# Pacing the later embedding gathers on the GpSimd queue with filler memsets

A Trainium2 kernel in raw Bass, reviewed for correctness before it was run.

## The reference

~~~python
import numpy as np
import jax
import jax.numpy as jnp
def _softmax(x, axis=-1):
    return jax.nn.softmax(x, axis=axis)
def _gelu(x):
    return jax.nn.gelu(x, approximate=True)
def _silu(x):
    return jax.nn.silu(x)
def _sigmoid(x):
    return jax.nn.sigmoid(x)
def _layernorm(x, axis=-1, eps=1e-05):
    m = jnp.mean(x, axis=axis, keepdims=True)
    v = jnp.var(x, axis=axis, keepdims=True)
    return (x - m) / jnp.sqrt(v + eps)
def _scatter_add(tgt, idx, src, axis=0):
    return tgt.at[idx].add(src)
def _segment_sum(src, seg, n):
    return jax.ops.segment_sum(src, seg, n)
kernel_name = 'mk_dlrm_tower_d1_rec_r8_ae8f63'
def setup_inputs(seed: int=0):
    np.random.seed(seed)
    _w = jnp.asarray
    def _rec_inputs():
        import jax
        import jax.numpy as jnp
        _tk = jax.random.key(seed)
        dense_ctx = jax.random.normal(jax.random.fold_in(_tk, 190), (512, 16), jnp.float32)
        ids = jnp.stack([jax.random.randint(jax.random.fold_in(_tk, 200 + f), (512,), 0, v, jnp.int32) for f, v in enumerate([1000, 125000, 12500, 1000, 12500, 1250, 1000, 12500, 1250, 1000, 1250, 1250, 12500, 12500, 1000, 12500, 1250, 1000, 1250, 12500, 1000, 1000, 12500, 1000, 1000, 1000, 1000])], axis=1)
        tbl_0 = 0.05 * jax.random.normal(jax.random.fold_in(_tk, 500 + 0), (1000, 128), jnp.float32)
        tbl_1 = 0.05 * jax.random.normal(jax.random.fold_in(_tk, 500 + 1), (125000, 128), jnp.float32)
        tbl_2 = 0.05 * jax.random.normal(jax.random.fold_in(_tk, 500 + 2), (12500, 128), jnp.float32)
        tbl_3 = 0.05 * jax.random.normal(jax.random.fold_in(_tk, 500 + 3), (1000, 128), jnp.float32)
        tbl_4 = 0.05 * jax.random.normal(jax.random.fold_in(_tk, 500 + 4), (12500, 128), jnp.float32)
        tbl_5 = 0.05 * jax.random.normal(jax.random.fold_in(_tk, 500 + 5), (1250, 128), jnp.float32)
        tbl_6 = 0.05 * jax.random.normal(jax.random.fold_in(_tk, 500 + 6), (1000, 128), jnp.float32)
        tbl_7 = 0.05 * jax.random.normal(jax.random.fold_in(_tk, 500 + 7), (12500, 128), jnp.float32)
        tbl_8 = 0.05 * jax.random.normal(jax.random.fold_in(_tk, 500 + 8), (1250, 128), jnp.float32)
        tbl_9 = 0.05 * jax.random.normal(jax.random.fold_in(_tk, 500 + 9), (1000, 128), jnp.float32)
        tbl_10 = 0.05 * jax.random.normal(jax.random.fold_in(_tk, 500 + 10), (1250, 128), jnp.float32)
        tbl_11 = 0.05 * jax.random.normal(jax.random.fold_in(_tk, 500 + 11), (1250, 128), jnp.float32)
        tbl_12 = 0.05 * jax.random.normal(jax.random.fold_in(_tk, 500 + 12), (12500, 128), jnp.float32)
        tbl_13 = 0.05 * jax.random.normal(jax.random.fold_in(_tk, 500 + 13), (12500, 128), jnp.float32)
        tbl_14 = 0.05 * jax.random.normal(jax.random.fold_in(_tk, 500 + 14), (1000, 128), jnp.float32)
        tbl_15 = 0.05 * jax.random.normal(jax.random.fold_in(_tk, 500 + 15), (12500, 128), jnp.float32)
        tbl_16 = 0.05 * jax.random.normal(jax.random.fold_in(_tk, 500 + 16), (1250, 128), jnp.float32)
        tbl_17 = 0.05 * jax.random.normal(jax.random.fold_in(_tk, 500 + 17), (1000, 128), jnp.float32)
        tbl_18 = 0.05 * jax.random.normal(jax.random.fold_in(_tk, 500 + 18), (1250, 128), jnp.float32)
        tbl_19 = 0.05 * jax.random.normal(jax.random.fold_in(_tk, 500 + 19), (12500, 128), jnp.float32)
        tbl_20 = 0.05 * jax.random.normal(jax.random.fold_in(_tk, 500 + 20), (1000, 128), jnp.float32)
        tbl_21 = 0.05 * jax.random.normal(jax.random.fold_in(_tk, 500 + 21), (1000, 128), jnp.float32)
        tbl_22 = 0.05 * jax.random.normal(jax.random.fold_in(_tk, 500 + 22), (12500, 128), jnp.float32)
        tbl_23 = 0.05 * jax.random.normal(jax.random.fold_in(_tk, 500 + 23), (1000, 128), jnp.float32)
        tbl_24 = 0.05 * jax.random.normal(jax.random.fold_in(_tk, 500 + 24), (1000, 128), jnp.float32)
        tbl_25 = 0.05 * jax.random.normal(jax.random.fold_in(_tk, 500 + 25), (1000, 128), jnp.float32)
        tbl_26 = 0.05 * jax.random.normal(jax.random.fold_in(_tk, 500 + 26), (1000, 128), jnp.float32)
        _rk = jax.random.fold_in(_tk, 7)
        W_top1 = 0.0521996 * jax.random.normal(jax.random.fold_in(_tk, 801), (367, 512), jnp.float32)
        W_top2 = 0.0441942 * jax.random.normal(jax.random.fold_in(_tk, 802), (512, 256), jnp.float32)
        W_top3 = 0.0625 * jax.random.normal(jax.random.fold_in(_tk, 803), (256, 1), jnp.float32)
        b_top1 = jnp.zeros((512,), jnp.float32)
        b_top2 = jnp.zeros((256,), jnp.float32)
        return (dense_ctx, ids, tbl_0, tbl_1, tbl_2, tbl_3, tbl_4, tbl_5, tbl_6, tbl_7, tbl_8, tbl_9, tbl_10, tbl_11, tbl_12, tbl_13, tbl_14, tbl_15, tbl_16, tbl_17, tbl_18, tbl_19, tbl_20, tbl_21, tbl_22, tbl_23, tbl_24, tbl_25, tbl_26, W_top1, b_top1, W_top2, b_top2, W_top3)
    dense_ctx, ids, tbl_0, tbl_1, tbl_2, tbl_3, tbl_4, tbl_5, tbl_6, tbl_7, tbl_8, tbl_9, tbl_10, tbl_11, tbl_12, tbl_13, tbl_14, tbl_15, tbl_16, tbl_17, tbl_18, tbl_19, tbl_20, tbl_21, tbl_22, tbl_23, tbl_24, tbl_25, tbl_26, W_top1, b_top1, W_top2, b_top2, W_top3 = _rec_inputs()
    def _L0_rec_setup():
        import jax, jax.numpy as jnp
        import numpy as np
        B, F, D = (2048, 27, 128)
        _TRIL_I, _TRIL_J = np.tril_indices(F, k=-1)
        key = jax.random.key(seed)
        features = jax.random.normal(key, (B, F, D), dtype=jnp.float32)
        return {'features': features}
    _L0_rec_all = _L0_rec_setup()
    _L0_rec_in = {k: v for k, v in _L0_rec_all.items() if k in ()}
    del _L0_rec_all
    return {'dense_ctx': dense_ctx, 'ids': ids, 'tbl_0': tbl_0, 'tbl_1': tbl_1, 'tbl_2': tbl_2, 'tbl_3': tbl_3, 'tbl_4': tbl_4, 'tbl_5': tbl_5, 'tbl_6': tbl_6, 'tbl_7': tbl_7, 'tbl_8': tbl_8, 'tbl_9': tbl_9, 'tbl_10': tbl_10, 'tbl_11': tbl_11, 'tbl_12': tbl_12, 'tbl_13': tbl_13, 'tbl_14': tbl_14, 'tbl_15': tbl_15, 'tbl_16': tbl_16, 'tbl_17': tbl_17, 'tbl_18': tbl_18, 'tbl_19': tbl_19, 'tbl_20': tbl_20, 'tbl_21': tbl_21, 'tbl_22': tbl_22, 'tbl_23': tbl_23, 'tbl_24': tbl_24, 'tbl_25': tbl_25, 'tbl_26': tbl_26, 'W_top1': W_top1, 'b_top1': b_top1, 'W_top2': W_top2, 'b_top2': b_top2, 'W_top3': W_top3}
def reference(dense_ctx, ids, tbl_0, tbl_1, tbl_2, tbl_3, tbl_4, tbl_5, tbl_6, tbl_7, tbl_8, tbl_9, tbl_10, tbl_11, tbl_12, tbl_13, tbl_14, tbl_15, tbl_16, tbl_17, tbl_18, tbl_19, tbl_20, tbl_21, tbl_22, tbl_23, tbl_24, tbl_25, tbl_26, W_top1, b_top1, W_top2, b_top2, W_top3):
    import jax
    import jax.numpy as jnp
    def _L0_rec_ref(features):
        import jax, jax.numpy as jnp
        import numpy as np
        B, F, D = (2048, 27, 128)
        _TRIL_I, _TRIL_J = np.tril_indices(F, k=-1)
        xactions = jnp.einsum('bfd,bgd->bfg', features, features)
        activations = xactions[:, _TRIL_I, _TRIL_J]
        return activations
    e = jnp.stack([tbl_0[ids[:, 0]], tbl_1[ids[:, 1]], tbl_2[ids[:, 2]], tbl_3[ids[:, 3]], tbl_4[ids[:, 4]], tbl_5[ids[:, 5]], tbl_6[ids[:, 6]], tbl_7[ids[:, 7]], tbl_8[ids[:, 8]], tbl_9[ids[:, 9]], tbl_10[ids[:, 10]], tbl_11[ids[:, 11]], tbl_12[ids[:, 12]], tbl_13[ids[:, 13]], tbl_14[ids[:, 14]], tbl_15[ids[:, 15]], tbl_16[ids[:, 16]], tbl_17[ids[:, 17]], tbl_18[ids[:, 18]], tbl_19[ids[:, 19]], tbl_20[ids[:, 20]], tbl_21[ids[:, 21]], tbl_22[ids[:, 22]], tbl_23[ids[:, 23]], tbl_24[ids[:, 24]], tbl_25[ids[:, 25]], tbl_26[ids[:, 26]]], axis=1)
    z = _L0_rec_ref(e)
    z = z.reshape(z.shape[0], -1)
    h = jnp.concatenate([z, dense_ctx], axis=1)
    h = jnp.maximum(h @ W_top1 + b_top1, 0.0)
    h = jnp.maximum(h @ W_top2 + b_top2, 0.0)
    y = h @ W_top3
    return y
_drawn_inputs = setup_inputs
def setup_inputs(seed=0):
    import zlib
    import numpy as np
    out = dict(_drawn_inputs(seed))
    spreads = {'b_top1': (0.0, 0.1), 'b_top2': (0.0, 0.1)}
    factors = {}
    for name, (base, spread) in spreads.items():
        noise = np.random.default_rng([zlib.crc32(name.encode()), seed]).standard_normal(out[name].shape)
        drawn = base * np.exp(spread * noise) if base else spread * noise
        out[name] = jnp.asarray(drawn.astype(out[name].dtype))
    for name, factor in factors.items():
        out[name] = (out[name] * factor).astype(out[name].dtype)
    return out
~~~

## The kernel before

This version passed the check below.

~~~python
from contextlib import ExitStack
import concourse.bass as bass
from concourse import mybir
F32 = mybir.dt.float32
F32R = mybir.dt.float32r
F16 = mybir.dt.float16
I32 = mybir.dt.int32
U32 = mybir.dt.uint32
ALU = mybir.AluOpType
ACT = mybir.ActivationFunctionType
P = 128
DMA = 16
FEATURES = 27
D = 128
LOOKED = [0, 3, 6, 9, 14, 17, 20, 21, 23, 24, 25, 26]
GATHERED = [[1, 2, 4, 5], [7, 8, 10, 11], [12, 13, 15, 16], [18, 19, 22]]
FEATURE_AT = [*LOOKED, *(f for group in GATHERED for f in group)]
CHUNKS = 8
VOCAB = P * CHUNKS
N_LOOK = len(LOOKED)
N_GATHER = FEATURES - N_LOOK
GROUPS = len(GATHERED)
TILES = 4
TURNS = TILES * GROUPS
RING = 2
HIGHS = 3
FIRST_ONEHOTS = 5
ROWS = 3
COMPARED = CHUNKS - 1
ONEHOTS = 10
SIDE = FEATURES - 1
SLOTS = 32
WEIGHTS = SLOTS + SIDE
QUARTERS = 4
STEPS = 8
G_RING = 3
PARTS = [(0, 2), (2, 3), (3, 4)]
WIDEST = 2 * P
def pair_of(i):
    return i * (i - 1) // 2
def turned_by_dve(n):
    return n >= 3 * GROUPS and n % 2 == 0
def turned_before(n, dve):
    return sum(turned_by_dve(x) == dve for x in range(n))
def build(nc, dense_ctx, ids_rows, ids_look, tbl_look, tables, W_top1, b_top1, W_top2, b_top2, W_top3, y):
    batch, n_dense = dense_ctx.shape
    n_in, n_h1 = W_top1.shape
    n_h2 = W_top2.shape[1]
    pairs = pair_of(FEATURES)
    k1 = [(k, min(P, n_in - k)) for k in range(0, n_in, P)]
    m1, m2 = n_h1 // P, n_h2 // P
    half1 = m1 // 2
    parts = [(a * P, b * P) for a, b in PARTS]
    assert n_in == pairs + n_dense and m2 == 2 and m1 == 4 and batch == TILES * P
    with ExitStack() as ctx:
        def sb(name, shape, dt=F32):
            return ctx.enter_context(nc.sbuf_tensor(name, shape, dt))
        def ps(name, shape):
            return ctx.enter_context(nc.psum_tensor(name, shape, F32))
        def sem(name):
            return ctx.enter_context(nc.semaphore(name))
        ident = sb("ident", [P, P])
        vocab_col = sb("vocab_col", [P, CHUNKS], I32)
        vocab = sb("vocab", [P, CHUNKS])
        ids_all = sb("ids_all", [P, TILES, FEATURES], I32)
        early = sb("early", [P, N_LOOK * CHUNKS * D])
        ids_row = sb("ids_row", [P, ROWS, batch], I32)
        high = sb("high", [P, HIGHS, CHUNKS, D], F32R)
        low = sb("low", [P, RING, CHUNKS, D], F32R)
        onehot = sb("onehot", [P, ONEHOTS, batch], F32R)
        distance = sb("distance", [P, batch], F16)
        X = sb("X", [P, 2, N_GATHER, D])
        ET = sb("ET", [P, batch, SLOTS])
        Z = sb("Z", [P, TILES, len(k1) * P])
        ZT = sb("ZT", [P, len(k1), batch])
        h1T = sb("h1T", [P, m1, WIDEST])
        h2T = sb("h2T", [P, m2, WIDEST])
        w1 = sb("w1", [P, len(k1), n_h1])
        w2 = sb("w2", [P, m1, n_h2])
        w3 = sb("w3", [P, m2])
        b1 = sb("b1", [P, m1])
        b2 = sb("b2", [P, m2])
        y_sb = sb("y_sb", [1, batch])
        ps_l = [ps(f"ps_l{i}", [P, 512]) for i in range(2)]
        ps_i = [ps(f"ps_i{i}", [P, 512]) for i in range(2)]
        ps_x = [ps(f"ps_x{i}", [P, 4, P]) for i in range(2)]
        ps_g = [ps(f"ps_g{i}", [P, 512]) for i in range(2)]
        tbl = early[:, 0:N_LOOK * CHUNKS * D].rearrange("v (f c d) -> v f c d", f=N_LOOK, c=CHUNKS)
        G = early[0:SIDE, 0:G_RING * SIDE * P].rearrange("j (t i p) -> j t i p", t=G_RING, i=SIDE)
        ident_zero, ident_ready = sem("ident_zero"), sem("ident_ready")
        numbered, vocab_ready = sem("numbered"), sem("vocab_ready")
        ids_in, row_in = sem("ids_in"), [sem(f"row_in{b}") for b in range(ROWS)]
        high_ready, low_ready = sem("high_ready"), sem("low_ready")
        tbl_in = [sem(f"tbl_in{f}") for f in range(N_LOOK)]
        onehot_ready, distance_ready, onehot_act = sem("onehot_ready"), sem("distance_ready"), sem("onehot_act")
        chunk_done, et_l = sem("chunk_done"), sem("et_l")
        edge_ready = sem("edge_ready")
        x_in = [[sem(f"x_in{b}{g}") for g in range(GROUPS)] for b in range(2)]
        turned = sem("turned")
        et_x_dve, et_x_act = sem("et_x_dve"), sem("et_x_act")
        dense_in, w1_in, w2_in, small_in = sem("dense_in"), sem("w1_in"), sem("w2_in"), sem("small_in")
        dots, g_dve, g_act = sem("dots"), sem("g_dve"), sem("g_act")
        z_laid, z_kept, z_turned, zt_kept = sem("z_laid"), sem("z_kept"), sem("z_turned"), sem("zt_kept")
        h1_done, h1_dve, h1_act = sem("h1_done"), sem("h1_dve"), sem("h1_act")
        h2_done, h2_dve, h2_act = sem("h2_done"), sem("h2_dve"), sem("h2_act")
        y_done, y_kept, y_out = sem("y_done"), sem("y_kept"), sem("y_out")
        block = ctx.enter_context(nc.Block())
        @block.sync
        def _(sp):
            def load_row(f):
                if f >= ROWS:
                    sp.wait_ge(onehot_ready, (f - ROWS + 1) * COMPARED)
                    sp.wait_ge(onehot_act, f - ROWS + 1)
                sp.dma_start(ids_row[:, f % ROWS, :], ids_look[f:f + 1, :].to_broadcast([P, batch])).then_inc(row_in[f % ROWS], DMA)
            def load_table(f):
                sp.dma_start(tbl[:, f, :, :].rearrange("v c d -> v (c d)"), tbl_look[f, :, :]).then_inc(tbl_in[f], DMA)
            sp.dma_start(ids_all[:, :, :], ids_rows.rearrange("(t p) f -> p t f", t=TILES)).then_inc(ids_in, DMA)
            load_table(0)
            load_table(1)
            load_row(2)
            load_table(2)
            for f in range(3, N_LOOK):
                load_row(f)
                load_table(f)
            sp.dma_start(Z[:, :, pairs:n_in], dense_ctx.rearrange("(t p) c -> p t c", t=TILES)).then_inc(dense_in, DMA)
            for c, (k, kn) in enumerate(k1):
                sp.dma_start(w1[0:kn, c, :], W_top1[k:k + kn, :]).then_inc(w1_in, DMA)
            sp.dma_start(w2[:, :, :], W_top2.rearrange("(c p) n -> p c n", p=P)).then_inc(w2_in, DMA)
            with nc.allow_non_contiguous_dma(reason="biases and W_top3, one value per partition"):
                sp.dma_start(b1[:, :], b_top1.rearrange("(m p) -> p m", p=P)).then_inc(small_in, DMA)
                sp.dma_start(b2[:, :], b_top2.rearrange("(m p) -> p m", p=P)).then_inc(small_in, DMA)
                sp.dma_start(w3[:, :], W_top3.rearrange("(m p) o -> p (m o)", p=P)).then_inc(small_in, DMA)
            sp.wait_ge(y_kept, len(PARTS))
            sp.dma_start(y.rearrange("b o -> o b"), y_sb[:, :]).then_inc(y_out, DMA)
            sp.wait_ge(y_out, DMA)
        @block.gpsimd
        def _(pool):
            pool.memset(ident[:, :], 0.0).then_inc(ident_zero, 1)
            pool.iota(vocab_col[:, :], pattern=[[1, CHUNKS]], base=0, channel_multiplier=CHUNKS).then_inc(numbered, 1)
            pool.wait_ge(ident_zero, 1)
            pool.affine_select(out=ident[:, :], in_=ident[:, :], compare_op=ALU.not_equal, fill=1.0,
                               base=0, pattern=[[-1, P]], channel_multiplier=1).then_inc(ident_ready, 1)
            pool.wait_ge(ids_in, DMA)
            for t in range(TILES):
                at = 0
                for g, group in enumerate(GATHERED):
                    if t >= 2:
                        pool.wait_ge(turned, (t - 2) * GROUPS + g + 1)
                    for f in group:
                        pool.indirect_dma_start(
                            out=X[:, t % 2, at, :], out_offset=None, in_=tables[f][:, :],
                            in_offset=bass.IndirectOffsetOnAxis(ap=ids_all[:, t, f:f + 1].bitcast(U32), axis=0),
                        ).then_inc(x_in[t % 2][g], DMA)
                        at += 1
        @block.tensor
        def _(pe):
            def look_up(f):
                pe.wait_ge(high_ready, f + 1)
                pe.wait_ge(low_ready, f + 1)
                if f >= 2:
                    pe.wait_ge(et_l, f - 1)
                for c in range(CHUNKS):
                    at = f * CHUNKS + c
                    if c < COMPARED:
                        pe.wait_ge(onehot_ready, f * COMPARED + c + 1)
                    else:
                        pe.wait_ge(onehot_act, f + 1)
                    pe.matmul(ps_l[f % 2][:, 0:batch], high[:, f % HIGHS, c, :], onehot[:, at % ONEHOTS, :],
                              start=(c == 0), stop=False)
                    pe.matmul(ps_l[f % 2][:, 0:batch], low[:, f % RING, c, :], onehot[:, at % ONEHOTS, :],
                              start=False, stop=(c == CHUNKS - 1)).then_inc(chunk_done, 1)
            def turn(n):
                t, g = divmod(n, GROUPS)
                size = len(GATHERED[g])
                at = sum(len(x) for x in GATHERED[:g])
                pe.wait_ge(x_in[t % 2][g], (t // 2 + 1) * DMA * size)
                if n >= 2:
                    if turned_by_dve(n - 2):
                        pe.wait_ge(et_x_dve, turned_before(n - 1, True))
                    else:
                        pe.wait_ge(et_x_act, turned_before(n - 1, False))
                for x in range(size):
                    last = pe.transpose(ps_x[n % 2][:, x, :], X[:, t % 2, at + x, :], ident[:, :])
                last.then_inc(turned, 1)
            def products(t, r):
                e = t * QUARTERS + r
                if r == 0:
                    if t == 0:
                        pe.wait_ge(et_l, N_LOOK)
                        pe.wait_ge(edge_ready, 2)
                    if turned_before((t + 1) * GROUPS, True):
                        pe.wait_ge(et_x_dve, turned_before((t + 1) * GROUPS, True))
                    pe.wait_ge(et_x_act, turned_before((t + 1) * GROUPS, False))
                if e >= 2:
                    pe.wait_ge(g_dve, 2 * (e - 1))
                    pe.wait_ge(g_act, 2 * (e - 1))
                for n in range(STEPS):
                    for h in range(2):
                        first = t * P + 64 * h + 2 * (r * STEPS + n)
                        two = ET[:, first:first + 2, :]
                        last = pe.matmul(ps_g[e % 2][64 * h:64 * h + WEIGHTS, n * 2 * SIDE:(n + 1) * 2 * SIDE],
                                         two.rearrange("d s f -> d (s f)")[:, 0:WEIGHTS], two[:, :, 1:FEATURES],
                                         start=True, stop=True)
                last.then_inc(dots, 1)
            def lay(t):
                pe.wait_ge(g_dve, 2 * QUARTERS * (t + 1))
                pe.wait_ge(g_act, 2 * QUARTERS * (t + 1))
                if t:
                    pe.wait_ge(z_kept, t)
                for i in range(1, FEATURES):
                    last = pe.transpose(ps_i[0][:, pair_of(i):pair_of(i + 1)], G[0:i, t % G_RING, i - 1, :],
                                        ident[0:i, 0:i])
                last.then_inc(z_laid, 1)
            def turn_z(t):
                pe.wait_ge(z_kept, t + 1)
                if t == 0:
                    pe.wait_ge(dense_in, DMA)
                else:
                    pe.wait_ge(zt_kept, t)
                for c, (k, kn) in enumerate(k1):
                    last = pe.transpose(ps_i[1][:, c * P:(c + 1) * P], Z[:, t, k:k + P], ident[:, :])
                last.then_inc(z_turned, 1)
            def first_layer(n):
                start, end = parts[n]
                w = end - start
                pe.wait_ge(zt_kept, end // P)
                if n == 0:
                    pe.wait_ge(w1_in, len(k1) * DMA)
                else:
                    pe.wait_ge(h2_act, n)
                for m in range(m1):
                    if n and m == half1:
                        pe.wait_ge(y_kept, n)
                    for c, (k, kn) in enumerate(k1):
                        last = pe.matmul(ps_l[m // half1][:, (m % half1) * w:(m % half1 + 1) * w],
                                         w1[0:kn, c, m * P:(m + 1) * P], ZT[0:kn, c, start:end],
                                         start=(c == 0), stop=(c == len(k1) - 1))
                    if m % half1 == half1 - 1:
                        last.then_inc(h1_done, 1)
            def second_layer(n):
                start, end = parts[n]
                w = end - start
                if n == 0:
                    pe.wait_ge(w2_in, DMA)
                pe.wait_ge(h1_act, (n + 1) * half1)
                for m in range(m2):
                    for c in range(m1):
                        if m == 0 and c == half1:
                            pe.wait_ge(h1_dve, (n + 1) * half1)
                        last = pe.matmul(ps_l[m][:, 0:w], w2[:, c, m * P:(m + 1) * P], h1T[:, c, 0:w],
                                         start=(c == 0), stop=(c == m1 - 1))
                    last.then_inc(h2_done, 1)
            def third_layer(n):
                start, end = parts[n]
                w = end - start
                if n == 0:
                    pe.wait_ge(small_in, 3 * DMA)
                pe.wait_ge(h2_act, n + 1)
                pe.wait_ge(h2_dve, n + 1)
                for c in range(m2):
                    last = pe.matmul(ps_l[1][0:1, WIDEST:WIDEST + w], w3[:, c:c + 1], h2T[:, c, 0:w],
                                     start=(c == 0), stop=(c == m2 - 1))
                last.then_inc(y_done, 1)
            look_up(0)
            pe.wait_ge(ident_ready, 1)
            turn(0)
            look_up(1)
            look_up(2)
            turn(1)
            look_up(3)
            turn(2)
            look_up(4)
            turn(3)
            look_up(5)
            look_up(6)
            turn(4)
            look_up(7)
            turn(5)
            look_up(8)
            turn(6)
            look_up(9)
            turn(7)
            look_up(10)
            look_up(11)
            turn(8)
            products(0, 0)
            products(0, 1)
            products(0, 2)
            products(0, 3)
            products(1, 0)
            lay(0)
            products(1, 1)
            turn_z(0)
            products(1, 2)
            turn(9)
            products(1, 3)
            turn(10)
            lay(1)
            turn_z(1)
            first_layer(0)
            turn(11)
            second_layer(0)
            turn(12)
            products(2, 0)
            products(2, 1)
            third_layer(0)
            products(2, 2)
            turn(13)
            products(2, 3)
            lay(2)
            turn(14)
            turn_z(2)
            first_layer(1)
            turn(15)
            products(3, 0)
            products(3, 1)
            second_layer(1)
            products(3, 2)
            products(3, 3)
            third_layer(1)
            lay(3)
            turn_z(3)
            first_layer(2)
            second_layer(2)
            third_layer(2)
        def et_part(n):
            t, g = divmod(n, GROUPS)
            size = len(GATHERED[g])
            at = N_LOOK + sum(len(x) for x in GATHERED[:g])
            return ET[:, t * P:(t + 1) * P, at:at + size], ps_x[n % 2][:, 0:size, :].rearrange("d f p -> d p f")
        def g_part(t, r, q):
            first = 32 * q + r * STEPS
            bank = ps_g[(t * QUARTERS + r) % 2][32 * q:32 * q + SIDE, 0:STEPS * 2 * SIDE]
            bank = bank.rearrange("j (p s i) -> j s i p", s=2, i=SIDE)
            return G[:, t % G_RING, :, first:first + STEPS], bank[:, q % 2, :, :]
        @block.vector
        def _(dve):
            def subtract(f):
                dve.wait_ge(high_ready, f + 1)
                if f >= RING:
                    dve.wait_ge(chunk_done, (f - RING + 1) * CHUNKS)
                dve.tensor_tensor(low[:, f % RING, :, :].rearrange("v c d -> v (c d)"),
                                  tbl[:, f, :, :].rearrange("v c d -> v (c d)"),
                                  high[:, f % HIGHS, :, :].rearrange("v c d -> v (c d)").bitcast(F32),
                                  ALU.subtract).then_inc(low_ready, 1)
            def make_onehot(f, first, end):
                dve.wait_ge(row_in[f % ROWS], (f // ROWS + 1) * DMA)
                for c in range(first, end):
                    at = f * CHUNKS + c
                    if at >= ONEHOTS:
                        dve.wait_ge(chunk_done, at - ONEHOTS + 1)
                    dve.tensor_scalar(onehot[:, at % ONEHOTS, :], ids_row[:, f % ROWS, :], vocab[:, c:c + 1], None,
                                      ALU.is_equal).then_inc(onehot_ready, 1)
            def keep_turned(n):
                dve.wait_ge(turned, n + 1)
                dve.tensor_copy(*et_part(n)).then_inc(et_x_dve, 1)
            def keep_products(t, r):
                dve.wait_ge(dots, t * QUARTERS + r + 1)
                if r == 0 and t >= G_RING:
                    dve.wait_ge(z_laid, t - G_RING + 1)
                for q in range(2):
                    dve.tensor_copy(*g_part(t, r, q)).then_inc(g_dve, 1)
            def keep_z(t):
                dve.wait_ge(z_laid, t + 1)
                dve.tensor_copy(Z[:, t, 0:pairs], ps_i[0][:, 0:pairs]).then_inc(z_kept, 1)
            def keep_h1(n):
                w = parts[n][1] - parts[n][0]
                dve.wait_ge(h1_done, n * 2 + 2)
                if n:
                    dve.wait_ge(h2_done, m2 * n)
                for m in range(half1, m1):
                    dve.tensor_scalar(h1T[:, m, 0:w], ps_l[1][:, (m - half1) * w:(m - half1 + 1) * w],
                                      b1[:, m:m + 1], 0.0, ALU.add, ALU.max).then_inc(h1_dve, 1)
            def keep_h2(n):
                w = parts[n][1] - parts[n][0]
                dve.wait_ge(h2_done, n * m2 + 2)
                if n:
                    dve.wait_ge(y_done, n)
                dve.tensor_scalar(h2T[:, 1, 0:w], ps_l[1][:, 0:w], b2[:, 1:2], 0.0, ALU.add, ALU.max).then_inc(h2_dve, 1)
            def keep_y(n):
                start, end = parts[n]
                dve.wait_ge(y_done, n + 1)
                dve.tensor_copy(y_sb[:, start:end], ps_l[1][0:1, WIDEST:WIDEST + end - start]).then_inc(y_kept, 1)
            dve.memset(Z[:, :, n_in:len(k1) * P], 0.0).then_inc(edge_ready, 1)
            dve.memset(ET[:, 0:batch:2, FEATURES:SLOTS], 0.0).then_inc(edge_ready, 1)
            dve.wait_ge(vocab_ready, 1)
            make_onehot(0, 0, FIRST_ONEHOTS)
            subtract(0)
            make_onehot(0, FIRST_ONEHOTS, COMPARED)
            for f in range(1, N_LOOK):
                subtract(f)
                make_onehot(f, 0, COMPARED)
            dve.wait_ge(small_in, 3 * DMA)
            keep_products(0, 0)
            keep_products(0, 1)
            keep_products(0, 2)
            keep_products(0, 3)
            keep_products(1, 0)
            keep_z(0)
            keep_products(1, 1)
            keep_products(1, 2)
            keep_products(1, 3)
            keep_z(1)
            keep_h1(0)
            keep_h2(0)
            keep_turned(12)
            keep_products(2, 0)
            keep_products(2, 1)
            keep_y(0)
            keep_products(2, 2)
            keep_products(2, 3)
            keep_z(2)
            keep_turned(14)
            keep_h1(1)
            keep_products(3, 0)
            keep_products(3, 1)
            keep_h2(1)
            keep_products(3, 2)
            keep_products(3, 3)
            keep_y(1)
            keep_z(3)
            keep_h1(2)
            keep_h2(2)
            keep_y(2)
        @block.scalar
        def _(act):
            def keep_high(f):
                act.wait_ge(tbl_in[f], DMA)
                if f >= HIGHS:
                    act.wait_ge(chunk_done, (f - HIGHS + 1) * CHUNKS)
                act.copy(high[:, f % HIGHS, :, :].rearrange("v c d -> v (c d)"),
                         tbl[:, f, :, :].rearrange("v c d -> v (c d)")).then_inc(high_ready, 1)
            def last_onehot(f):
                at = f * CHUNKS + COMPARED
                act.wait_ge(row_in[f % ROWS], (f // ROWS + 1) * DMA)
                if f:
                    act.wait_ge(onehot_act, f)
                else:
                    act.wait_ge(vocab_ready, 1)
                act.activation(distance[:, :], ids_row[:, f % ROWS, :], ACT.Abs, bias=vocab[:, COMPARED:CHUNKS],
                               scale=-1.0).then_inc(distance_ready, 1)
                act.wait_ge(distance_ready, f + 1)
                if at >= ONEHOTS:
                    act.wait_ge(chunk_done, at - ONEHOTS + 1)
                act.activation(onehot[:, at % ONEHOTS, :], distance[:, :], ACT.Relu, bias=1.0, scale=-1.0) \
                   .then_inc(onehot_act, 1)
            def keep_looked_up(f):
                act.wait_ge(chunk_done, (f + 1) * CHUNKS)
                act.copy(ET[:, :, f], ps_l[f % 2][:, 0:batch]).then_inc(et_l, 1)
            def keep_turned(n):
                act.wait_ge(turned, n + 1)
                act.copy(*et_part(n)).then_inc(et_x_act, 1)
            def keep_products(t, r):
                act.wait_ge(dots, t * QUARTERS + r + 1)
                if r == 0 and t >= G_RING:
                    act.wait_ge(z_laid, t - G_RING + 1)
                for q in range(2, 4):
                    act.copy(*g_part(t, r, q)).then_inc(g_act, 1)
            def keep_zt(t):
                act.wait_ge(z_turned, t + 1)
                act.copy(ZT[:, :, t * P:(t + 1) * P],
                         ps_i[1][:, 0:len(k1) * P].rearrange("z (c p) -> z c p", c=len(k1))).then_inc(zt_kept, 1)
            def keep_h1(n):
                w = parts[n][1] - parts[n][0]
                act.wait_ge(h1_done, n * 2 + 1)
                if n:
                    act.wait_ge(h2_done, m2 * n)
                for m in range(half1):
                    act.activation(h1T[:, m, 0:w], ps_l[0][:, m * w:(m + 1) * w], ACT.Relu, bias=b1[:, m:m + 1]) \
                       .then_inc(h1_act, 1)
            def keep_h2(n):
                w = parts[n][1] - parts[n][0]
                act.wait_ge(h2_done, n * m2 + 1)
                if n:
                    act.wait_ge(y_done, n)
                act.activation(h2T[:, 0, 0:w], ps_l[0][:, 0:w], ACT.Relu, bias=b2[:, 0:1]).then_inc(h2_act, 1)
            act.dma_start(ids_row[:, 0, :], ids_look[0:1, :].to_broadcast([P, batch])).then_inc(row_in[0], DMA)
            act.dma_start(ids_row[:, 1, :], ids_look[1:2, :].to_broadcast([P, batch])).then_inc(row_in[1], DMA)
            act.wait_ge(numbered, 1)
            act.copy(vocab[:, :], vocab_col[:, :]).then_inc(vocab_ready, 1)
            keep_high(0)
            keep_high(1)
            last_onehot(0)
            keep_high(2)
            last_onehot(1)
            keep_looked_up(0)
            keep_turned(0)
            keep_high(3)
            last_onehot(2)
            keep_looked_up(1)
            keep_high(4)
            last_onehot(3)
            keep_looked_up(2)
            keep_turned(1)
            keep_high(5)
            last_onehot(4)
            keep_looked_up(3)
            keep_turned(2)
            keep_high(6)
            last_onehot(5)
            keep_looked_up(4)
            keep_turned(3)
            keep_high(7)
            last_onehot(6)
            keep_looked_up(5)
            keep_high(8)
            last_onehot(7)
            keep_looked_up(6)
            keep_turned(4)
            keep_high(9)
            last_onehot(8)
            keep_looked_up(7)
            keep_turned(5)
            keep_high(10)
            last_onehot(9)
            keep_looked_up(8)
            keep_turned(6)
            keep_high(11)
            last_onehot(10)
            keep_looked_up(9)
            keep_turned(7)
            last_onehot(11)
            keep_looked_up(10)
            keep_looked_up(11)
            keep_turned(8)
            act.wait_ge(small_in, 3 * DMA)
            keep_products(0, 0)
            keep_products(0, 1)
            keep_products(0, 2)
            keep_products(0, 3)
            keep_products(1, 0)
            keep_products(1, 1)
            keep_zt(0)
            keep_products(1, 2)
            keep_turned(9)
            keep_products(1, 3)
            keep_turned(10)
            keep_zt(1)
            keep_h1(0)
            keep_turned(11)
            keep_h2(0)
            keep_products(2, 0)
            keep_products(2, 1)
            keep_products(2, 2)
            keep_turned(13)
            keep_products(2, 3)
            keep_zt(2)
            keep_h1(1)
            keep_turned(15)
            keep_products(3, 0)
            keep_products(3, 1)
            keep_h2(1)
            keep_products(3, 2)
            keep_products(3, 3)
            keep_zt(3)
            keep_h1(2)
            keep_h2(2)
def kernel(**inputs):
    import numpy as np
    import concourse.bacc as bacc
    from concourse import mybir
    from concourse.bass_utils import run_bass_kernel_spmd
    nc = bacc.Bacc("TRN2", target_bir_lowering=False, num_devices=1)
    arrays, aps = {}, {}
    def give(name, value):
        value = np.ascontiguousarray(value)
        arrays[f"in_{name}"] = value
        aps[name] = nc.dram_tensor(f"in_{name}", value.shape, mybir.dt.from_np(value.dtype),
                                   kind="ExternalInput").ap()
        return aps[name]
    ids = np.asarray(inputs["ids"])
    batch = ids.shape[0]
    order = [32 * (2 * (p // 64) + p % 2) + p % 64 // 2 for p in range(P)]
    placed = ids.reshape(TILES, P, FEATURES)[:, order].reshape(batch, FEATURES)
    row_of = []
    for i in range(FEATURES):
        for j in range(i):
            a, b = FEATURE_AT[i], FEATURE_AT[j]
            row_of.append(pair_of(max(a, b)) + min(a, b))
    W1 = np.asarray(inputs["W_top1"])
    row_of.extend(range(len(row_of), W1.shape[0]))
    looked = np.zeros((N_LOOK, VOCAB, D), np.float32)
    for n, f in enumerate(LOOKED):
        table = np.asarray(inputs[f"tbl_{f}"])
        assert table.shape[0] <= VOCAB
        looked[n, :table.shape[0]] = table
    tables = {f: give(f"tbl_{f}", inputs[f"tbl_{f}"]) for group in GATHERED for f in group}
    y = nc.dram_tensor("out_y", (batch, 1), mybir.dt.float32, kind="ExternalOutput").ap()
    build(nc, give("dense_ctx", inputs["dense_ctx"]), give("ids", placed),
          give("ids_look", placed[:, LOOKED].T), give("tbl_look", looked.reshape(N_LOOK, P, CHUNKS * D)), tables,
          give("W_top1", W1[row_of]), give("b_top1", inputs["b_top1"]), give("W_top2", inputs["W_top2"]),
          give("b_top2", inputs["b_top2"]), give("W_top3", inputs["W_top3"]), y)
    result = run_bass_kernel_spmd(nc, [arrays], core_ids=[0])
    return result.results[0]["out_y"]
~~~

## The change

The kernel fetches fifteen of its embedding features per batch tile with indirect DMAs issued from the GpSimd queue. This change spreads out the issue of the last twenty of the sixty gathers by running a short `memset` on the same engine before each one. The memsets write a new scratch buffer `space` that nothing reads, so the data path and the existing semaphore counts stay as they were. The gathers should then compete less with other traffic while their tiles are not yet needed.

~~~diff
--- before.py
+++ after.py
@@ -35,8 +35,10 @@
 STEPS = 8
 G_RING = 3
 PARTS = [(0, 2), (2, 3), (3, 4)]
 WIDEST = 2 * P
+SPACED = 40
+SPACE = 256
 def pair_of(i):
     return i * (i - 1) // 2
 def turned_by_dve(n):
     return n >= 3 * GROUPS and n % 2 == 0
@@ -68,8 +70,9 @@
         high = sb("high", [P, HIGHS, CHUNKS, D], F32R)
         low = sb("low", [P, RING, CHUNKS, D], F32R)
         onehot = sb("onehot", [P, ONEHOTS, batch], F32R)
         distance = sb("distance", [P, batch], F16)
+        space = sb("space", [P, SPACE])
         X = sb("X", [P, 2, N_GATHER, D])
         ET = sb("ET", [P, batch, SLOTS])
         Z = sb("Z", [P, TILES, len(k1) * P])
         ZT = sb("ZT", [P, len(k1), batch])
@@ -146,8 +149,10 @@
                 for g, group in enumerate(GATHERED):
                     if t >= 2:
                         pool.wait_ge(turned, (t - 2) * GROUPS + g + 1)
                     for f in group:
+                        if t * N_GATHER + at >= SPACED:
+                            pool.memset(space[:, :], 0.0)
                         pool.indirect_dma_start(
                             out=X[:, t % 2, at, :], out_offset=None, in_=tables[f][:, :],
                             in_offset=bass.IndirectOffsetOnAxis(ap=ids_all[:, t, f:f + 1].bitcast(U32), axis=0),
                         ).then_inc(x_in[t % 2][g], DMA)
~~~

## The check

The check is the build for the chip, then a run in the instruction-level simulator with its race detector on. The run must end, and the outputs must be finite and agree with the reference within bounds. The ways it can end:

A. it passes
B. a data race: two accesses to the same memory (SBUF, PSUM or DRAM) that nothing orders, a PSUM bank conflict among them
C. a semaphore race: a wait that different increments can meet, or an increment or clear that is not ordered with a wait and can change what the wait sees
D. deadlock or hang: instructions wait on each other for ever, whether the build finds the cycle, the simulator stops, or the run times out
E. NaN or inf turns up in an output or on the way
F. wrong values: finite, but they differ from the reference by more than the check allows
G. a read of memory that was never written or still holds another tile's data, or an access out of bounds
H. the build refuses the kernel: no space, an operand or instruction that the hardware rules do not allow, or a check of the builder such as low-precision accumulation
I. the chip stops the program with an error

## The review, before the run

**What the change executes.** `N_GATHER` is 27 − 12 = 15, so the gather index `t * N_GATHER + at` runs from 0 to 59. `>= SPACED` first holds at t = 2, at = 10, inside group 2 (at 8..11). That gives 5 memsets in tile 2 and 15 in tile 3, twenty in all. Each writes all of `space[:, :]`.

**Ordering of `space` (least trusted).** The line `pool.memset(space[:, :], 0.0)` has no `.then_inc`, and nothing waits on any of the twenty. The first two, at = 10 and at = 11, belong to the same group. Only one `indirect_dma_start` lies between them, and its semaphore tracks the gather alone. The two instructions write the same 1 KiB on each of 128 partitions with no completion edge.

The later `pool.wait_ge(turned, ...)` does not help this pair, because it runs once per group, before the `for f in group` loop. All four memsets of a full group in tile 3 are equally unordered among themselves.

Whether program order on one engine is enough is the real question. The Trainium skill, on the GPSIMD engine, says completion gates only what waits on the instruction's semaphore and does not hold back the next Pool instruction. On silicon each core would rewrite its own partitions with the same zero, so no value can change. A detector that needs a semaphore edge still sees write against write.

The existing code points to that stricter rule. The in-place `affine_select` waits on `ident_zero`. On ScalarE, rewriting `distance` waits on `onehot_act` for the previous read by the same engine, and `distance_ready` orders the read after the write. The other reused SBUF buffers (`ids_row`, `high`, `low`, `onehot`, `X`, `G`, `h1T`, `h2T`) are rewritten only after a semaphore from the consumer. Apart from PE writes into PSUM, `space` is the only buffer rewritten with no completion edge.

**Space.** Per partition the tensors sum to about 210,960 bytes including the new 1,024; the largest are `ET` 65,536, `early` 49,152, `onehot` 20,480 and `X` 15,360. The usable amount is about 208 KiB. It fits with roughly 2 KB left, even with the smallest tensors padded to 32 bytes.

**Gather semaphores.** `x_in[t % 2][g]` still receives 16 per gather. `turn` still waits for `(t // 2 + 1) * DMA * size`. The second use of an `X` half is issued only after `turned` reaches `(t - 2) * GROUPS + g + 1`. The memsets increment nothing, so every count is unchanged.

**Deadlock.** A memset waits on nothing, so it adds no edge to a cycle. It only delays gathers, and PE, VectorE and ScalarE already wait for those.

**Interference.** `space` has its own allocation and overlaps neither `X`, `ids_all` nor `early`. Only GpSimd touches it. Holding the SBUF port shared with VectorE changes timing only.

**Legality and uninitialised reads.** A 256-element fp32 SBUF memset on GpSimd is ordinary, like the one on `ident`. `space` is never read, so its unwritten state before the first memset is harmless.

**Index and numerics.** `at` is reset per tile and incremented after each gather, as before. The gather operands, transposes, dot products and dense layers are untouched.

**What would make it pass.** It passes if the detector accepts in-order writes by one engine to the same bytes as ordered. Nothing in the previous version shows that it does outside TensorE.

A: 0.34, B: 0.57, C: 0.01, D: 0.02, E: 0.005, F: 0.01, G: 0.005, H: 0.035, I: 0.005

Forecast: B

## The result

The version failed with a data race.

~~~text
RaceCondition: Single-core race (core 0)
WRITE(space) without proper synchronization with prior op WRITE(space) which is Pool instruction #49, but this WRITE is only synchronized with Pool instructions through #8.
Prior Instruction I-236 :  PL Memset out=[dt.float32@space_set:[[256, 128], [1, 256]]] mode=Const constant=0 
Current Instruction I-240 :  PL Memset out=[dt.float32@space_set:[[256, 128], [1, 256]]] mode=Const constant=0 
~~~

## The repair

A later version passed the same check. Against the failing version:

~~~diff
--- before.py
+++ after.py
@@ -99,7 +99,7 @@
         chunk_done, et_l = sem("chunk_done"), sem("et_l")
         edge_ready = sem("edge_ready")
         x_in = [[sem(f"x_in{b}{g}") for g in range(GROUPS)] for b in range(2)]
-        turned = sem("turned")
+        turned, spaced = sem("turned"), sem("spaced")
         et_x_dve, et_x_act = sem("et_x_dve"), sem("et_x_act")
         dense_in, w1_in, w2_in, small_in = sem("dense_in"), sem("w1_in"), sem("w2_in"), sem("small_in")
         dots, g_dve, g_act = sem("dots"), sem("g_dve"), sem("g_act")
@@ -151,7 +151,8 @@
                         pool.wait_ge(turned, (t - 2) * GROUPS + g + 1)
                     for f in group:
                         if t * N_GATHER + at >= SPACED:
-                            pool.memset(space[:, :], 0.0)
+                            pool.memset(space[:, :], 0.0).then_inc(spaced, 1)
+                            pool.wait_ge(spaced, t * N_GATHER + at - SPACED + 1)
                         pool.indirect_dma_start(
                             out=X[:, t % 2, at, :], out_offset=None, in_=tables[f][:, :],
                             in_offset=bass.IndirectOffsetOnAxis(ap=ids_all[:, t, f:f + 1].bitcast(U32), axis=0),
~~~

## Which parts matter

Each of these was run through the same check:

- only the part of the repair at lines 102 to 102 (from `turned = sem("turned")`) of the failing version: failed with a data race, as before

## Why

The fault is the line `pool.memset(space[:, :], 0.0)`, placed before each late gather with no `.then_inc` and no wait. It runs when `t * N_GATHER + at >= SPACED`. With `N_GATHER` 15 and `SPACED` 40, that means tile 2 at positions 10 to 14 and all of tile 3, twenty memsets in all. Every one writes the whole of `space`.

Take the first two, at `t` = 2, `at` = 10 and 11. Both positions lie in the third group, `[12, 13, 15, 16]`, so only one gather stands between the two memsets. That gather increments `x_in`, which GpSimd never waits on. Nothing tells GpSimd that the first memset has completed before the second writes the same bytes.

The waits on `turned` do not supply the missing edge, even between groups. In tile `t` they wait for `(t - 2) * GROUPS + g + 1`, which is at most 4 in tile 2 and at most 8 in tile 3. Those values count `turn(0)` to `turn(7)`, which depend on gathers of tiles 0 and 1. Those gathers were all issued before the first memset, so no completion of a memset is implied.

The tool says this in its own terms: the later write is "only synchronized with Pool instructions through #8", while the earlier write is "Pool instruction #49". Issue order on this engine did not count as ordering. The message does not name the loop trip. It does not say what instruction #8 is either; the `affine_select`, reached through `ident_ready`, the transposes and `turned`, is a plausible candidate only.

The repair adds `.then_inc(spaced, 1)` to the memset and, straight after it, `pool.wait_ge(spaced, t * N_GATHER + at - SPACED + 1)`. The wait values run from 1 to 20 and the memsets add one each, so each wait needs every memset up to and including the one just issued. The next memset cannot start until the previous one has completed. This creates a real order between the writes and does not merely quiet the check. It also makes each late gather issue after its memset has finished, which affects pacing and not the race.

The changed declaration, `turned, spaced = sem("turned"), sem("spaced")`, only creates the semaphore. Run alone, it failed with the race as before. The other hunk needs the name it declares. Neither of that hunk's two lines was run without the other. By the code, the increment alone would order nothing, and the wait alone would never be met (both not run).

## On a chip

On a chip no wrong value is to be expected: every memset writes the same zeros, nothing reads `space`, and the Trainium skill's GPSIMD engine page gives each core its own partitions of every instruction and places its stale-read hazard in partitions that a different core wrote. This rests on the code and that page; no chip run is shown.

## The review in hindsight

The review was right. What decided it was noting that the memset "has no `.then_inc`, and nothing waits on any of the twenty", and then comparing it with the in-place `affine_select` and the rewriting of `distance`, where this kernel puts a semaphore between accesses by one engine. That comparison pointed to program order not being enough, and the run bore it out.

One reason was true of the pair it named but too narrow. The review said the `turned` wait "does not help this pair, because it runs once per group, before the `for f in group` loop". Its position is not the main point. The value `(t - 2) * GROUPS + g + 1` counts transposes of tiles 0 and 1, whose gathers come before every memset. By the code, moving that wait inside the loop would order no two memsets, and memsets in different groups are unordered too. Reading the wait values, 8 at most, against the first trip with a memset would have shown all nineteen consecutive pairs exposed.

## What to carry to other kernels

When filler or pacing work is added to hand-synchronised code, check its scratch buffer like any other: look for a completion edge between two writes of the same SBUF bytes by one engine, even if nobody reads the result. In this run the race detector did not accept issue order on GpSimd as that edge. A wait already present in the loop helps only if the count it reaches depends on the instruction to be ordered. Declaring a semaphore orders nothing; here the race went away with the increment on the write and a wait for that increment before the next write.
